# A change to a kernel

A Trainium2 kernel in raw Bass. Each change is traced through the code before it is run; then its result is given, and at the end why.

## The inputs

From the reference program:

~~~python
kernel_name = 'mk_adaln_ffn_d2_seqx_r8_8e9ffb'
~~~

The reference program's inputs, by name, type and shape:

~~~text
x: float32 [128, 32, 128]
cond_8: float32 [128, 8]
L0_cond_W_base: float32 [128, 128]
L0_cond_b_base: float32 [128]
L0_cond_As: float32 [8, 16, 128]
L0_cond_Bs: float32 [8, 128, 16]
L0_ffn_kernel: bfloat16 [128, 128]
L0_ffn_input_scale: float32 [1]
L0_ffn_kernel_scale: float32 [1]
L0_ffn_bias: bfloat16 [128]
L1_cond_weight: float32 [8, 128, 128]
L1_cond_mask: float32 [128, 128]
L1_cond_bias: float32 [128]
L1_ffn_ln1_g: float32 [128]
L1_ffn_ln1_b: float32 [128]
L1_ffn_ln2_g: float32 [128]
L1_ffn_ln2_b: float32 [128]
L1_ffn_wq: float32 [128, 128]
L1_ffn_bq: float32 [128]
L1_ffn_wk: float32 [128, 128]
L1_ffn_bk: float32 [128]
L1_ffn_wv: float32 [128, 128]
L1_ffn_bv: float32 [128]
L1_ffn_wo: float32 [128, 128]
L1_ffn_bo: float32 [128]
L1_ffn_gate_w: float32 [128, 8]
L1_ffn_gate_b: float32 [8]
L1_ffn_w1: float32 [8, 128, 512]
L1_ffn_b1: float32 [8, 512]
L1_ffn_w2: float32 [8, 512, 128]
L1_ffn_b2: float32 [8, 128]
~~~

## The kernel

This version passes the check below. Parts that the changes do not touch are left out, as marked.

~~~python
from contextlib import ExitStack
import numpy as np
import concourse.bass as bass
from concourse import mybir
F32 = mybir.dt.float32
BF16 = mybir.dt.bfloat16
U32 = mybir.dt.uint32
ALU = mybir.AluOpType
ACT = mybir.ActivationFunctionType
AX = mybir.AxisListType
P = 128
B, S, H = 128, 32, 128
N_TOK = B * S
G = 8
R = 16
LORA_SCALE = 2.0
NH, D = 16, 8
E, F = 8, 512
EPS = 1e-5
CHUNK = 512
NC = N_TOK // CHUNK
CB = CHUNK // S
NG = CHUNK // P
GB = P // S
HQ = 4
NI = H // 32
FB = F // P
ROW = 2 * H + 1
REGION = N_TOK + P
NT = (N_TOK + E * (P - 1)) // P
SNAP = 6
NT1 = SNAP * (CHUNK // P) - (E - 1)
NT2 = NT - NT1
NF1, NF2 = -(-NT1 // 4), -(-NT2 // 4)
NEARLY = 2
PAD_ID = 65536
FP8_MAX_IN = 464.0
F32_MAX = 3.4028234e38
MIX_BANK = (1, 2, 1, 3)
FIRST_STEPS, FIRST_PAIR = 24, 19
SECOND_STEPS, SECOND_PAIR = 20, 15
SETUP_STEPS = 13
W1_WIDTH = F + FB + H
NDMA = 8
# ... lines 45 to 57 stand in the diff
    ctx = ExitStack()
# ... lines 59 to 65 stand in the diff
            wo_mm xp ln2 rstd2 nmr2 hn2 resid tr2 hn2_t gate_mm pick rank_mm ids ids_cast slot scattered
            sched1 sched2 pads rows_in0 rows_in1 rows_in2 rows_in3 w1_in0 w1_in1 w1_in2 w1_in3 w1_copy t_tr t_xt mid_mm relu_a relu_v out_mm
            tiles_tr1 tiles_tr2 res fin stored0 stored1 stored2 stored3 held_pe held_dve held_pool""".split()
        sem = {n: ctx.enter_context(nc.semaphore(n)) for n in names}
        def wait(eng, name, value):
            if isinstance(value, int) and value <= 0:
                return
            eng.wait_ge(sem[name], value)
        def wait_turn(eng, name, s, u, turns):
            wait(eng, f"{name}{u}", (16 // turns) * (s - u) + 16)
        def hold(eng, name):
            eng.sem_inc(sem[name], 1)
        pk = [sb(f"pack{n}_sb", [P, w]) for n, w in enumerate(WIDTH)]
        col = {}
        for n, part in enumerate(PACK):
            at = 0
            for name, w in part:
                col[name] = pk[n][:, at:at + w]
                at += w
        k8_in = sb("k8_in", [P, H], BF16)
        bias8_in = sb("bias8_in", [P, 1], BF16)
        k8f = sb("k8f", [P, H])
        k8_magic = sb("k8_magic", [P, H])
        k8_guard = sb("k8_guard", [P, H])
        k8 = sb("k8", [P, H], BF16)
        bias8f = sb("bias8f", [P, 1])
        r_in = sb("r_in", [P, 1])
        r_k = sb("r_k", [P, 1])
        s_out = sb("s_out", [P, 1])
        bk_mask = sb("bk_mask", [P, HQ])
        minus_half = sb("minus_half", [P, NG])
        ones_b = sb("ones_b", [P, P], BF16)
        upper_b = sb("upper_b", [P, P], BF16)
        pad = sb("pad", [P, ROW])
# ... lines 100 to 173 left out
        so = ctx.enter_context(nc.psum_tensor("so", [P, 4, 512], F32))
        dn = [ctx.enter_context(nc.psum_tensor(f"d{n}", [P, 512], F32)) for n in range(4)]
# ... lines 176 to 180 left out
        def gates(m):
            return dn[3] if isinstance(m, int) and m >= NC - 2 else dn[0]
        def turned_back(j):
            return dn[3] if isinstance(j, int) and j == NC - 1 else dn[1]
        def heads_out(h):
            return so[:, :, :].rearrange("p b (g h s) -> p (b g) h s", g=NG, h=HQ)[:, :, h, :]
        def setup_dve(dve):
            done = sem["setup"]
# ... lines 189 to 198 left out
        def setup_k8_dve(dve):
            done = sem["setup"]
            dve.wait_ge(sem["in8"], 32)
            dve.tensor_scalar(k8f[:, :], k8_in[:, :], r_k[:, 0:1], None, ALU.mult).then_inc(done, 1)
            dve.wait_ge(done, 7)
            dve.tensor_scalar(k8_magic[:, :].bitcast(U32), k8f[:, :].bitcast(U32), 0x7F800000, None,
                              ALU.bitwise_and).then_inc(done, 1)
            dve.tensor_scalar(k8_guard[:, :], k8f[:, :], F32_MAX / FP8_MAX_IN, 0.0, ALU.mult,
                              ALU.mult).then_inc(done, 1)
            dve.wait_ge(done, 9)
            dve.tensor_scalar(k8_magic[:, :], k8_magic[:, :], 2.0 ** -6, 1.5 * 2.0 ** 20, ALU.max,
                              ALU.mult).then_inc(done, 1)
            dve.wait_ge(done, 10)
            dve.tensor_tensor(k8_magic[:, :], k8_magic[:, :], k8_guard[:, :], ALU.add).then_inc(done, 1)
            dve.wait_ge(done, 11)
            dve.tensor_tensor(k8f[:, :], k8f[:, :], k8_magic[:, :], ALU.add).then_inc(done, 1)
            dve.wait_ge(done, 12)
            dve.tensor_tensor(k8[:, :], k8f[:, :], k8_magic[:, :], ALU.subtract).then_inc(done, 1)
            dve.wait_ge(done, 13)
        def setup2_dve(dve):
            done = sem["setup2"]
# ... lines 220 to 226 left out
        def split_dve(dve, n, bias, count):
            done = sem["split"]
# ... lines 229 to 239 left out
        def split_mix_dve(dve):
            dve.memset(sel_b[:, :], 0.0).then_inc(sem["sel"], 1)
            dve.wait_ge(sem["sel"], 1)
            for u in range(3):
                dve.memset(sel_b[32 * u:32 * u + 1, :], 1.0).then_inc(sem["sel"], 1)
            split_dve(dve, 0, col["mix_bias"], 0)
        def split_out_dve(dve):
            dve.wait_ge(sem["bias_mm"], 1)
            dve.tensor_tensor(bo2[:, :], so[:, 0, 0:H], col["bo"], ALU.add).then_inc(sem["setup2"], 1)
            dve.wait_ge(sem["setup2"], 5)
# ... lines 250 to 262 left out
        def bank_mid(s, k):
            n = 0 if k < 3 else 2
            return dn[n][:, (k % 3) * P:(k % 3 + 1) * P] if side(s) == 0 else so[:, n, (k % 3) * P:(k % 3 + 1) * P]
        def bank_turn(s):
            return dn[1][:, 0:P] if side(s) == 0 else so[:, 1, 0:P]
        def bank_out(s):
            n = 2 if s < NT1 else 3
            return dn[n][:, P:P + H] if side(s) == 0 else so[:, n, P:P + H]
# ... lines 271 to 277 left out
        def pad_rows(eng, e):
            eng.wait_ge(sem["consts"], 10)
# ... lines 280 to 282 left out
        def moe_sp(sp):
            expert = expert_words(sp)
            def load_rows(s):
                u = s % 4
                table, n = (rows1_u, s) if s < NT1 else (rows2_u, s - NT1)
                row = sp.value_load(table[0:1, n:n + 1], min_val=0, max_val=E * REGION)
                wait(sp, "res", s - 3)
                wait(sp, "t_tr", s - 3)
                wait(sp, f"stored{u}", 4 * (s - u) - 16)
                sp.dma_start(rin[s % 8][:, :], routed[bass.ds(row, P), :]).then_inc(sem[f"rows_in{u}"], 16)
            def load_w1(s):
                u = s % 4
                wait(sp, "res", s - 3)
                wait(sp, "mid_mm", s - 3)
                wait(sp, "relu_a", 3 * (s - 3))
                wait(sp, "relu_v", s - 3)
                sp.dma_start(w1s[u][:, :], w1[bass.ds(expert(s) * P, P), :]).then_inc(sem[f"w1_in{u}"], 16)
            sp.wait_ge(sem["sched1"], FIRST_STEPS)
            sp.wait_ge(sem["scattered"], 16 * NG * SNAP)
            for s in range(NT1):
# ... lines 303 to 305 left out
                if s >= NT1 - E // 2:
                    pad_rows(sp, s - (NT1 - E // 2))
            sp.wait_ge(sem["sched2"], SECOND_STEPS)
            sp.wait_ge(sem["pads"], 16 * (E + 1))
            sp.wait_ge(sem["scattered"], 16 * NG * NC)
            for s in range(NT1, NT):
                load_rows(s)
        def moe_pe(pe):
# ... lines 314 to 322 left out
            def hidden(s):
# ... lines 324 to 332 left out
                for k in range(FB):
# ... lines 334 to 336 left out
                    mm = pe.matmul(bank_mid(s, k), w1s[s % 4][:, k * P:(k + 1) * P], xt[s % 2][:, :], start=True, stop=True)
                mm.then_inc(sem["mid_mm"], 1)
            def output(s):
# ... lines 340 to 346 left out
                for k in range(FB):
                    mm = pe.matmul(bank_out(s), mid[s % 2][:, k, :], col["w2"][:, bass.ds(e * F + k * H, H)],
                                   start=(k == 0), stop=(k == FB - 1))
                mm.then_inc(sem["out_mm"], 1)
# ... lines 351 to 357 left out
        def pairs_pe(pe, bank, name):
            for k in range(2):
                mm = pe.transpose(bank[0:1, k * P:(k + 1) * P], sched["pair"][:, k:k + 1], col["ident"])
            mm.then_inc(sem[name], 1)
# ... lines 362 to 379 left out
        def tables_dve(dve):
# ... lines 381 to 418 left out
            def first_b():
                wait(dve, "tiles_tr1", 1)
                packed(link1, dn[2], rows1_u, eights1_u, t["fours1"], NT1, NF1)
# ... lines 422 to 435 left out
            def second_b():
                wait(dve, "tiles_tr2", 1)
                packed(link2, dn[3], rows2_u, eights2_u, t["fours"], NT2, NF2)
# ... lines 439 to 504 left out
                u = s % 4
                wait_turn(pool, "rows_in", s, u, 4)
                wait(pool, "t_tr", s + 1)
                weights(pool, s)
                wait(pool, "fin", s - 3)
                hold(pool, "held_pool")
                pool.tensor_tensor(res[u][:, :], rin[s % 8][:, H:2 * H], w1s[u][:, F + FB:], ALU.add).then_inc(sem["res"], 1)
            def store(s):
                u = s % 4
                wait(pool, "res", s + 1)
                wait(pool, "fin", s + 1)
                hold(pool, "held_pool")
                pool.indirect_dma_start(out, bass.IndirectOffsetOnAxis(rin[s % 8][:, 2 * H:ROW].bitcast(U32), 0), ob[u][:, :], None,
                                        bounds_check=N_TOK - 1, oob_is_err=False).then_inc(sem[f"stored{u}"], 16)
            def step(s):
                if not ends(s) and not ends(s + 1):
                    residual(s + 2)
                store(s)
            return residual, store, step
        block = ctx.enter_context(nc.Block())
        def run(eng, iteration, between=None):
            iteration(0, None, None, None, 0)
            if between:
                between(eng)
            iteration(1, 0, None, None, 1)
            iteration(2, 1, 0, None, 0)
            loops = (NC - 3) // 2
            with eng.Fori(0, loops) as i:
                for u in range(2):
                    m = 2 * i + u
                    iteration(m + 3, m + 2, m + 1, m, (u + 1) % 2)
            for m in range(2 * loops, NC):
                iteration(*(c if c < NC else None for c in (m + 3, m + 2, m + 1)), m, (m + 1) % 2)
        @block.sync
# ... lines 539 to 551 stand in the diff
            run(sp, iteration)
            sp.wait_ge(sem["consts"], 10)
            sp.dma_start(routed[E * REGION:E * REGION + P, :], pad[:, :]).then_inc(sem["pads"], 16)
            moe_sp(sp)
        @block.tensor
        def _(pe):
            turn, hidden, output, step = moe_pe(pe)
            def late(m):
                return isinstance(m, int) and m >= NC - 2
# ... lines 561 to 567 stand in the diff
                return pe.matmul(bank[:, :], sel_b[0:96, :], b3[0:96, n, :].unsqueeze(1).to_broadcast([96, NG, H]),
                                 start=True, stop=False, skip_group_check=True)
            def scores(j, blocks):
                for g in range(NG):
                    for b in range(GB):
                        for i in blocks:
                            f = slice(32 * i, 32 * i + 32)
                            mm = pe.matmul(so[32 * b:32 * b + 32, i, g * P:(g + 1) * P],
                                           qt[f, (g * GB + b) * S:(g * GB + b + 1) * S],
                                           kx[f, g * GB + b, :, :].rearrange("p h s -> p (h s)"),
                                           start=True, stop=True, tile_position=(32 * i, 32 * b))
                            if (g, b) == (NG - 1, GB - 1):
                                mm.then_inc(sem["s_mm"], 1)
            def values(groups_of):
                for g in groups_of:
                    for b in range(GB):
                        f = slice(32 * b, 32 * b + 32)
                        for i in range(NI):
                            mm = pe.matmul(so[32 * i:32 * i + 32, b, g * P:(g + 1) * P],
                                           v[f, g, 32 * i:32 * i + 32], pt[f, i, g * P:(g + 1) * P],
                                           start=True, stop=True, tile_position=(32 * b, 32 * i))
                return mm
            def coded(a, n):
                wait(pe, "q8", 2 * (a + 1))
                wait(pe, "wb_out", 4 * a + 2)
                if n is not None:
                    wait(pe, "hn_t", n + 1)
                if isinstance(a, int) and a == 0:
                    pe.wait_ge(sem["setup"], SETUP_STEPS)
                pe.matmul(dn[2][:, :], k8[:, :], q8[:, :], start=True, stop=True).then_inc(sem["y_mm"], 1)
            def iteration(a, n, j, m, p):
                q = 1 - p
                if a is not None:
                    wait_turn(pe, "x_in", a, p, 2)
                    wait(pe, "q_out", a - 1)
                    pe.matmul(dn[0][:, :], col["lora_a"], xb[:, p, :], start=True, stop=True).then_inc(sem["h_mm"], 1)
                if m is not None:
                    wait(pe, "rcx", m + 1)
                    wait(pe, "kx_out", HQ * min(m + 2, NC) if isinstance(m, int) else HQ * (m + 2))
                    if isinstance(m, int) and m == NC - 1:
                        wait(pe, "slot", 5 * m)
                    for g in range(NG):
                        mm = pe.transpose(turned_back(m)[:, g * P:(g + 1) * P],
                                          rc[:, g * NH:(g + 1) * NH, :].rearrange("p h d -> p (h d)"), col["ident"])
                    mm.then_inc(sem["rt_mm"], 1)
                if a is not None:
                    wait(pe, "y_out", a)
                    pe.matmul(dn[2][:, :], col["w_base"], xb[:, p, :], start=True, stop=False)
                if m is not None:
                    wait(pe, "v_out", m + 2 if not isinstance(m, int) else min(m + 2, NC))
                    wait(pe, "hn2_t", m)
                    if isinstance(m, int) and m == 0:
                        pe.wait_ge(sem["split"], 6)
                    if isinstance(m, int) and m == NC - 1:
                        wait(pe, "o_t", m + 1)
                    bias(dn[3], 1)
                    wait(pe, "o_t", m + 1)
                    for g in range(NG):
                        mm = pe.matmul(dn[3][:, g * P:(g + 1) * P], o_t[:, g, :, :].rearrange("p b s -> p (b s)"),
                                       col["wo"], start=False, stop=(g == NG - 1), skip_group_check=True)
                    mm.then_inc(sem["wo_mm"], 1)
                if a is not None:
                    wait(pe, "hs", a + 1)
                    pe.matmul(dn[2][:, :], col["lora_b"], hs[:, :], start=False, stop=True).then_inc(sem["u_mm"], 1)
# ... lines 632 to 639 left out
                if n is not None:
                    wait(pe, "hs", a + 1 if a is not None else NC)
                    wait(pe, "q_out", n)
                    if isinstance(n, int) and n == 0:
                        pe.wait_ge(sem["split"], 3)
                        pe.wait_ge(sem["sel"], 4)
                    bias(dn[0], 0)
                    wait(pe, "x1", n + 1)
                    wait(pe, "wb_out", 4 * (n + 1))
                    for g in range(NG):
                        for b in range(GB):
                            c = g * GB + b
                            mm = pe.matmul(dn[0][32 * b:32 * b + 32, g * P:(g + 1) * P],
                                           x1[:, q, c * S:(c + 1) * S], wb[:, c, :], start=False,
                                           stop=(c == CB - 1), skip_group_check=True)
                    mm.then_inc(sem["z_mm"], 1)
                if a is not None:
                    wait(pe, "ybd", a + 1)
                    wait(pe, "wb_out", 4 * a)
                    if m is not None:
                        wait(pe, "o_t", m + 1)
                    elif n is not None:
                        wait(pe, "kx_out", HQ * n)
                    pe.wait_ge(sem["mix_masked"], 1)
                    mix(a, 0)
                if j is not None:
                    wait(pe, "o_t", j)
                    wait(pe, "q_out", j + 1)
                    wait(pe, "kx_out", HQ * (j + 1))
                    if isinstance(j, int) and j == 0:
                        pe.wait_ge(sem["setup2"], 5)
                    hold(pe, "held_pe")
                    scores(j, range(0, 2))
                    scores(j, range(2, NI))
                if a is not None:
                    wait(pe, "u_out", a + 1)
                    mix(a, 1)
                if m is not None:
                    wait(pe, "hn2", NG * (m + 1))
                    wait(pe, "xp", m + 1)
                    for g in range(NG):
                        mm = pe.transpose(dn[3][:, g * P:(g + 1) * P], rows[:, g, 0:H], col["ident"])
# ... lines 682 to 687 stand in the diff
                if late(m) and m == NC - 1:
                    step(4)
                if m is not None:
                    wait(pe, "hn2_t", m + 1)
                    if n is not None:
                        wait(pe, "z", n + 1)
                    else:
                        wait(pe, "slot", 5 * m)
                    for g in range(NG):
                        mm = pe.matmul(gates(m)[:, g * E:(g + 1) * E], hn2_t[:, g * P:(g + 1) * P], col["gate_w"],
                                       start=True, stop=True)
                    mm.then_inc(sem["gate_mm"], 1)
                if a is not None:
                    if m is not None:
                        wait(pe, "hn2_t", m + 1)
                    elif n is not None:
                        wait(pe, "v_out", n)
                    mix(a, 3)
                if late(m) and m == NC - 1:
                    step(5)
                if n is not None:
                    wait(pe, "hn", NG * (n + 1))
                    wait(pe, "wb_out", 4 * a + 2 if a is not None else 4 * NC)
                    wait(pe, "y_out", a if a is not None else NC)
                    for g in range(NG):
                        mm = pe.transpose(dn[2][:, g * P:(g + 1) * P], hn[:, g * P:(g + 1) * P], col["ident"])
                    mm.then_inc(sem["hn_tr"], 1)
                if m is not None:
                    wait(pe, "pick", 6 * (m + 1))
                    pe.matmul(gates(m)[:, 64:64 + NG * E], upper_b[:, :], oh_b[:, :, :].rearrange("p g e -> p (g e)"),
                              start=True, stop=False, skip_group_check=True)
                    for g in range(NG):
                        mm = pe.matmul(gates(m)[:, 64 + (g + 1) * E:64 + (NG + 1) * E].rearrange("p (g e) -> p g e", e=E),
                                       ones_b[:, :], oh_b[:, g, :].unsqueeze(1).to_broadcast([P, NG - g, E]),
                                       start=False, stop=(g == NG - 1), skip_group_check=True)
                    mm.then_inc(sem["rank_mm"], 1)
                if late(m) and m == NC - 2:
# ... lines 725 to 727 left out
                    pairs_pe(pe, dn[2], "tiles_tr1")
                if n is not None:
                    wait(pe, "hn_t", n + 1)
                    wait(pe, "wb_out", 4 * a + 3 if a is not None else 4 * NC)
                    pe.matmul(dn[1][:, :], col["wk"], hn_t[:, :], start=True, stop=True).then_inc(sem["qkv_mm"], 1)
# ... lines 733 to 736 left out
                    for g in range(NG):
                        mm = pe.transpose(dn[3][:, g * P:(g + 1) * P], x1[:, q, g * P:(g + 1) * P], col["ident"])
                    mm.then_inc(sem["x1_tr"], 1)
# ... lines 740 to 748 left out
                if n is not None:
                    if m is not None:
                        wait(pe, "slot", 5 * m + 2)
                    pe.matmul(dn[0][:, :], col["wq"], hn_t[:, :], start=True, stop=True).then_inc(sem["qkv_mm"], 1)
                if a is not None and not (isinstance(a, int) and a == 0):
                    coded(a, n)
                if n is not None:
                    wait(pe, "x1_tok", n + 1)
                    for g in range(NG):
                        mm = pe.matmul(dn[3][:, g * P:(g + 1) * P], hn_t[:, g * P:(g + 1) * P], col["wv"],
                                       start=True, stop=True)
                    mm.then_inc(sem["qkv_mm"], 1)
                if isinstance(a, int) and a == 1:
                    pe.wait_ge(sem["setup2"], 1)
                    pe.matmul(so[:, 0, 0:H], bv_b[:, :], col["wo"], start=True, stop=True).then_inc(sem["bias_mm"], 1)
                if late(m) and m == NC - 2:
                    pe.wait_ge(sem["in3"], 16)
                    output(0)
            pe.wait_ge(sem["in0"], 16)
            run(pe, iteration)
            for s in range(6, 10):
                step(s)
            wait(pe, "sched2", SECOND_PAIR)
            pairs_pe(pe, dn[3], "tiles_tr2")
            for s in range(10, NT1):
                step(s)
            turn(NT1)
            hidden(NT1)
            turn(NT1 + 1)
            for s in range(NT1, NT):
                step(s)
        @block.scalar
        def _(act):
            normed, relu, step = moe_act(act)
            def exponentials(j, blocks):
                for i in blocks:
                    wait(act, "ssub", NI * j + i + 1)
                    act.activation(pr[:, i, :], pr[:, i, :], ACT.Exp, scale=float(D) ** -0.5).then_inc(sem["sexp"], 1)
            def mix_out(a, k):
                wait(act, "wb_mm", 4 * a + k + 1)
                wait(act, "z_mm", a)
                act.activation(wb[:, :, 32 * k:32 * k + 32].rearrange("p b (u o) -> p b u o", u=2),
                               dn[MIX_BANK[k]][:, :].rearrange("p (u o b) -> p b u o", u=2, o=16),
                               ACT.Copy).then_inc(sem["wb_out"], 1)
            def masked(h):
                act.activation(kx[:, :, h, :], dn[1][:, :].rearrange("p (b s) -> p b s", s=S), ACT.Identity,
                               bias=bk_mask[:, h:h + 1], scale=col["mask_h"][:, h:h + 1]).then_inc(sem["kx_out"], 1)
            def coded(a):
                wait(act, "y_mm", a + 1)
                wait(act, "yb2", a)
# ... lines 799 to 804 stand in the diff
            def iteration(a, n, j, m, p):
                q = 1 - p
                last = isinstance(m, int) and m == NC - 1
                if a is not None:
                    wait(act, "u_mm", a + 1)
                    act.activation(ub[:, :], dn[2][:, :], ACT.Identity, bias=col["b_base"]).then_inc(sem["u_out"], 1)
                    wait(act, "u_out", a + 1)
                    wait(act, "pow2", a)
                    wait(act, "guard", a)
                    act.activation(uv[:, :], ub[:, :], ACT.Copy, scale=r_in[:, 0:1]).then_inc(sem["uv"], 1)
                    wait(act, "gv", a)
                    act.activation(uvs[:, :], ub[:, :], ACT.Copy, scale=r_in20[:, 0:1]).then_inc(sem["uvs"], 1)
                    mix_out(a, 0)
                if n is not None:
                    wait(act, "ln1", 2 * NG * n + NG)
                    wait(act, "xp", n - 1)
                    act.activation(z[:, q, :], dn[0][:, :], ACT.Copy).then_inc(sem["z"], 1)
                if last:
                    relu(1)
                    normed(2)
                    relu(2)
                    normed(3)
                    step(2)
                if m is not None:
                    wait(act, "nmr2", m + 1)
                    wait(act, "scattered", 16 * NG * m)
                    for g in range(NG):
                        act.activation(rows[:, g, 0:H], xp[:, g * P:(g + 1) * P], ACT.Identity,
                                       bias=nmr2[:, g:g + 1], scale=rs2[:, 1, g:g + 1]).then_inc(sem["hn2"], 1)
                if j is not None:
                    exponentials(j, range(0, 1))
                if a is not None:
                    mix_out(a, 1)
                if last:
                    step(3)
                if m is not None:
                    wait(act, "tr2", m + 1)
                    wait(act, "gate_mm", m)
                    act.activation(hn2_t[:, :], dn[3][:, :], ACT.Identity, bias=col["ln2_b"],
# ... lines 844 to 857 left out
                if isinstance(a, int) and a == 0:
                    coded(a)
                if n is not None:
                    wait(act, "hn_tr", n + 1)
                    wait(act, "qkv_mm", 3 * n)
                    act.activation(hn_t[:, :], dn[2][:, :], ACT.Identity, bias=col["ln1_b"],
# ... lines 864 to 869 left out
                    exponentials(j, range(3, NI))
                if n is not None:
                    wait(act, "qkv_mm", 3 * n + 1)
                    wait(act, "s_mm", NI * n)
                    for h in range(2):
                        masked(h)
                    wait(act, "x1_tr", n + 1)
                    wait(act, "resid", n - 1)
                    act.activation(x1_tok[:, q, :], dn[3][:, :], ACT.Copy).then_inc(sem["x1_tok"], 1)
                    for h in range(2, HQ):
                        masked(h)
                if j is not None:
                    wait(act, "pv_mm", j + 1)
                    wait(act, "o_t", j)
                    act.activation(acc[:, :, :], heads_out(0), ACT.Copy,
                                   scale=col["mask_h"][:, 0:1]).then_inc(sem["diag0"], 1)
                if n is not None:
                    wait(act, "qkv_mm", 3 * n + 2)
                    act.activation(qt[:, :], dn[0][:, :], ACT.Identity, bias=col["bq"]).then_inc(sem["q_out"], 1)
                if j is not None:
                    wait(act, "recip", j + 1)
                    wait(act, "rt_mm", j)
                    act.activation(rc[:, :, :], r64[:, :].unsqueeze(2).to_broadcast([P, NG * NH, D]),
                                   ACT.Copy).then_inc(sem["rcx"], 1)
                if a is not None and not (isinstance(a, int) and a == 0):
                    coded(a)
                if isinstance(m, int) and m == NC - 2:
                    normed(0)
                    relu(0)
                    normed(1)
                if n is not None:
                    wait(act, "qkv_mm", 3 * n + 3)
                    wait(act, "pv_mm", n)
# ... lines 903 to 910 stand in the diff
                step(s)
                if s >= NT1 - E // 2 - 3 and s < NT1 - 3:
                    pad_rows(act, E // 2 + s - (NT1 - E // 2 - 3))
            normed(NT1)
            normed(NT1 + 1)
            relu(NT1)
            for s in range(NT1, NT):
                step(s)
        @block.vector
        def _(dve):
            setup_dve(dve)
            first_pair, first_b, second_a, second_b = tables_dve(dve)
            relu, finish, step = moe_dve(dve)
            def norm(stats, mean_var, src, signal, count):
                for g in range(NG):
                    dve.bn_stats(stats[:, g, :], src(g)).then_inc(sem[signal], 1)
                wait(dve, signal, 2 * NG * count + NG)
                hold(dve, "held_dve")
                for g in range(NG):
                    dve.bn_aggr(mean_var[:, g, :], stats[:, g, :]).then_inc(sem[signal], 1)
            def pick(m):
                sums, first, order = (gates(m)[:, 128 * u:128 * u + NG * E].rearrange("p (g e) -> p g e", e=E)
                                      for u in (1, 2, 3))
                wait(dve, "gate_mm", m + 1)
                dve.tensor_tensor(sums, gates(m)[:, 0:NG * E].rearrange("p (g e) -> p g e", e=E),
                                  over_groups(col["gate_b"]), ALU.add).then_inc(sem["pick"], 1)
                wait(dve, "pick", 6 * m + 1)
                dve.tensor_reduce(lmax[:, :], sums, AX.X, ALU.max).then_inc(sem["pick"], 1)
                wait(dve, "pick", 6 * m + 2)
                dve.tensor_tensor(first, sums, lmax[:, :].unsqueeze(2).to_broadcast([P, NG, E]),
                                  ALU.is_equal).then_inc(sem["pick"], 1)
                wait(dve, "pick", 6 * m + 3)
                dve.tensor_tensor(order, first, over_groups(col["rank8"]), ALU.mult).then_inc(sem["pick"], 1)
# ... lines 944 to 972 left out
                                  m16.unsqueeze(2).to_broadcast([P, NG * HQ, S]),
                                  ALU.subtract).then_inc(sem["ssub"], 1)
            def other_head(j, h):
                wait(dve, "diag", 3 * j + h - 1)
                dve.scalar_tensor_tensor(acc[:, :, :], heads_out(h), col["mask_h"][:, h:h + 1], acc[:, :, :],
                                         ALU.mult, ALU.add).then_inc(sem["diag"], 1)
            def turned(j, i):
                wait(dve, "sexp", NI * j + i + 1)
                wait(dve, "pv_mm", j)
                dve.transpose(pt[:, i, :], pr[:, i, :]).then_inc(sem["st"], 1)
            def adapted(a):
                wait(dve, "h_mm", a + 1)
                wait(dve, "u_mm", a)
                dve.tensor_tensor(hs[:, :].rearrange("p (b s) -> p b s", s=S),
                                  dn[0][:, :].rearrange("p (b s) -> p b s", s=S),
                                  col["lora_w"][:, bass.ds(a * CB, CB)].unsqueeze(2).to_broadcast([P, CB, S]),
                                  ALU.mult).then_inc(sem["hs"], 1)
            def power(a):
                wait(dve, "uv", a + 1)
                wait(dve, "q8", 2 * a)
                dve.tensor_scalar(magic[:, :].bitcast(U32), uv[:, :].bitcast(U32), 0x7F800000, 0x00400000,
                                  ALU.bitwise_and, ALU.bitwise_or).then_inc(sem["pow2"], 1)
            def eighth(a):
                wait(dve, "pow2", a + 1)
                wait(dve, "gv", a + 1)
                dve.scalar_tensor_tensor(gv[:, :], magic[:, :], 1.5 * 2.0 ** -6, gv[:, :], ALU.max,
                                         ALU.add).then_inc(sem["q8"], 1)
                wait(dve, "q8", 2 * a + 1)
                wait(dve, "y_mm", a)
                dve.scalar_tensor_tensor(q8[:, :], magic[:, :], 1.5 * 2.0 ** -6, gv[:, :], ALU.max,
                                         ALU.subtract).then_inc(sem["q8"], 1)
            def iteration(a, n, j, m, p):
                q = 1 - p
# ... lines 1006 to 1012 stand in the diff
                    wait(dve, "diag", 3 * (m + 1))
                    wait(dve, "rt_mm", m + 1)
                    wait(dve, "wo_mm", m)
                    dve.tensor_tensor(o_t[:, :, :, :].rearrange("p g b s -> p b g s"),
                                      acc[:, :, :].rearrange("p (b g) s -> p b g s", b=GB),
                                      turned_back(m)[:, :].rearrange("p (g b s) -> p b g s", g=NG, b=GB),
                                      ALU.mult).then_inc(sem["o_t"], 1)
                if last:
                    finish(0)
# ... lines 1022 to 1029 stand in the diff
                    wait(dve, "wo_mm", m + 1)
                    wait(dve, "z", m + 1)
                    wait(dve, "resid", m)
                    wait(dve, "hn2", NG * m)
                    dve.tensor_tensor(xp[:, :], dn[3][:, :], z[:, q, :], ALU.add).then_inc(sem["xp"], 1)
                    wait(dve, "xp", m + 1)
                    norm(bn2, mv2, lambda g: xp[:, g * P:(g + 1) * P], "ln2", m)
                if n is not None:
                    wait(dve, "z_mm", n + 1)
                    norm(bn, mv, lambda g: dn[0][:, g * P:(g + 1) * P], "ln1", n)
                if last:
                    relu(1)
                    finish(1)
                    relu(2)
                if m is not None:
                    wait(dve, "rstd2", 2 * (m + 1))
                    dve.scalar_tensor_tensor(nmr2[:, :], mv2[:, :, 0], -1.0, rs2[:, 1, :], ALU.mult,
                                             ALU.mult).then_inc(sem["nmr2"], 1)
                if last:
                    step(2)
# ... lines 1050 to 1055 stand in the diff
                    wait(dve, "rstd1", 2 * (n + 1))
                    dve.scalar_tensor_tensor(nmr[:, :], mv[:, :, 0], -1.0, rs[:, 1, :], ALU.mult,
                                             ALU.mult).then_inc(sem["nmr1"], 1)
                if j is not None:
                    shifted(j, 1)
                    turned(j, 0)
                    shifted(j, 2)
                if last:
                    step(4)
                if m is not None:
                    pick(m)
                if last:
                    step(5)
                if j is not None:
                    shifted(j, 3)
                if early:
                    first_pair()
                if j is not None:
                    turned(j, 1)
                    turned(j, 2)
                if m is not None:
                    rank(m, p)
                if j is not None:
                    turned(j, 3)
                if m is not None:
                    place(m)
                if early:
                    first_b()
                if a is not None:
                    eighth(a)
                if isinstance(a, int) and a == 1:
                    split_out_dve(dve)
                if j is not None:
# ... lines 1089 to 1113 left out
        def _(pool):
            pool.memset(minus_half[:, :], -0.5).then_inc(sem["consts"], 1)
            pool.memset(pad[:, 0:2 * H], 0.0).then_inc(sem["consts"], 1)
            pool.memset(pad[:, 2 * H:ROW].bitcast(U32), PAD_ID).then_inc(sem["consts"], 1)
            pool.memset(ybd[:, :, :], 0.0).then_inc(sem["consts"], 1)
            for n in range(4):
                pool.memset(sched[f"c{n}"][:, :], 0.0).then_inc(sem["consts"], 1)
            pool.memset(sched["fours"][:, :], 0.0).then_inc(sem["consts"], 1)
            pool.memset(sched["fours1"][:, :], 0.0).then_inc(sem["consts"], 1)
            pool.wait_ge(sem["consts"], 10)
# ... lines 1124 to 1130 left out
            def summed(j, half):
                e32 = pr[:, 2 * half:2 * half + 2, :].rearrange("p i (n s) -> p (i n) s", s=S)
                f = slice(32 * half, 32 * half + 32)
                wait(pool, "sexp", NI * j + 2 * half + 2)
                pool.tensor_tensor(t16[:, f, :], e32[:, :, 0:16], e32[:, :, 16:32], ALU.add).then_inc(sem["sums"], 1)
                wait(pool, "sums", 6 * j + 3 * half + 1)
                pool.tensor_tensor(t8[:, f, :], t16[:, f, 0:8], t16[:, f, 8:16], ALU.add).then_inc(sem["sums"], 1)
                wait(pool, "sums", 6 * j + 3 * half + 2)
                wait(pool, "rsum", j)
                pool.tensor_tensor(t4[:, f, :], t8[:, f, 0:4], t8[:, f, 4:8], ALU.add).then_inc(sem["sums"], 1)
            def iteration(a, n, j, m, p):
                q = 1 - p
                if isinstance(a, int) and a == 0:
                    pool.wait_ge(sem["in1"], 16)
                if a is not None:
                    wait(pool, "wb_mm", 4 * a)
                    hold(pool, "held_pool")
                    pool.tensor_tensor(ybd[:, :, :],
                                       col["y_rep"][:, bass.ds(a * CB, CB)].unsqueeze(1).to_broadcast([P, 16, CB]),
                                       col["mask_o"].unsqueeze(2).to_broadcast([P, 16, CB]),
                                       ALU.mult).then_inc(sem["ybd"], 1)
                if m is not None:
                    rstd(rs2, mv2, "rstd2", "ln2", m)
                    if isinstance(m, int) and m == SNAP:
# ... lines 1155 to 1178 left out
                early, last = (isinstance(m, int) and m == k for k in (NC - 2, NC - 1))
# ... lines 1180 to 1204 left out
                    wait(pool, "x1_tr", a - 1)
                    pool.tensor_tensor(x1[:, p, :], xb[:, p, :], yb2[:, :], ALU.add).then_inc(sem["x1"], 1)
            run(pool, iteration)
            store(6)
            for s in range(7, NT1):
                step(s)
            residual(NT1)
            residual(NT1 + 1)
            for s in range(NT1, NT):
                step(s)
            for u in range(4):
                pool.wait_ge(sem[f"stored{u}"], 16 * ((NT - u + 3) // 4))
def shape_constants():
    p = np.arange(P)
    c = {
        "ident": np.eye(P),
        "mask_o": (p[:, None] // G == np.arange(16)),
        "mask_h": (p[:, None] % 32 // D == np.arange(HQ)),
        "upper": (p[:, None] < p[None, :]),
        "ids": p[:, None] + P * np.arange(N_TOK // P),
        "region": np.broadcast_to(REGION * np.arange(E), (P, E)),
        "rank8": np.broadcast_to(E - np.arange(E), (P, E)),
        "tile_no": p[:, None],
        "tile_at": P * p[:, None],
        "octal": np.broadcast_to(8 ** (np.arange(4 * NF2) % 4), (P, 4 * NF2)),
        "expert_no": np.broadcast_to(np.arange(E), (P, E)),
    }
    return {k: np.ascontiguousarray(x, np.float32) for k, x in c.items()}
def kernel(**inputs):
    import concourse.bacc as bacc
    from concourse.bass_utils import run_bass_kernel_spmd
    a = {k: np.asarray(x) for k, x in inputs.items()}
    def rows(x):
# ... lines 1238 to 1243 stand in the diff
    parts = shape_constants() | {
        "lora_a": a["L0_cond_As"].reshape(P, H).T,
        "w_base": a["L0_cond_W_base"].T,
        "lora_b": a["L0_cond_Bs"].transpose(0, 2, 1).reshape(P, H),
        "lora_w": np.repeat(a["cond_8"].T, R, axis=0),
        "b_base": column(a["L0_cond_b_base"]),
# ... lines 1250 to 1257 stand in the diff
        "ln2_g": column(a["L1_ffn_ln2_g"]), "ln2_b": column(a["L1_ffn_ln2_b"]),
        "bq": column(a["L1_ffn_bq"]), "bk": column(a["L1_ffn_bk"]),
        "mix_bias": rows(a["L1_cond_bias"]), "bv": column(a["L1_ffn_bv"]), "bo": rows(a["L1_ffn_bo"]),
        "gate_b": rows(a["L1_ffn_gate_b"]),
# ... lines 1262 to 1268 stand in the diff
    arrays["kernel8"] = np.ascontiguousarray(a["L0_ffn_kernel"])
    arrays["bias8"] = np.ascontiguousarray(a["L0_ffn_bias"].reshape(P, 1))
    nc = bacc.Bacc("TRN2", target_bir_lowering=False, num_devices=1)
    dram = {name: nc.dram_tensor(name, x.shape, mybir.dt.from_np(x.dtype), kind="ExternalInput").ap()
            for name, x in arrays.items()}
    out = nc.dram_tensor("out", (N_TOK, H), F32, kind="ExternalOutput").ap()
    build(nc, dram["x_t"], [dram[f"pack{n}"] for n in range(len(PACK))], dram["w1"], dram["kernel8"], dram["bias8"], out)
    r = run_bass_kernel_spmd(nc, [arrays], core_ids=[0])
    return np.asarray(r.results[0]["out"]).reshape(B, S, H)
~~~

## The check

Each version is built for the chip and then run in the instruction-level simulator with its race detector on. The run must end, and the outputs must be finite and agree with the reference within bounds. A version can fail by a data race, a semaphore race, a deadlock, NaN or inf, wrong values, a read of memory that it has not written, or a refusal by the build. The simulator fills memory that was never written with NaN and refuses most reads of bytes that still belong to an earlier tile. The race detector takes semaphore waits and drains, with what follows from them, as order. Queue order serves between TensorE's matmuls and transposes, except in the row-tile case below; on another engine it does not order a compute instruction's write after an earlier compute instruction's read, whatever the distance. It also counts as data races, when nothing orders them, two engines on one PSUM bank and 32-partition quadrant, reads included; two matmuls from different row tiles of one tiling mode into one bank and quadrant; and two Pool instructions in which different Q7 cores both read or both write the same 16 partitions, the cores being counted from each operand's start partition. A wait on an engine's compute instruction covers its earlier compute instructions. Most reads of SBUF or PSUM bytes last written under another tensor's name are refused, padding included.

## Change 1, to the kernel above

~~~diff
--- before.py
+++ after.py
@@ -45,13 +45,14 @@
 PACK = [
     [("lora_a", H), ("w_base", H), ("lora_b", H), ("lora_w", B), ("b_base", 1), ("s_in", 1), ("s_k", 1),
      ("mix_bias", H)],
-    [("mask_o", 16), ("y_rep", B), ("mix_w", G * H), ("mix_mask", G * H)],
+    [("mask_o", 16), ("y_rep", B), ("mix_w0", G * H // 2), ("mix_mask0", G * H // 2)],
     [("ident", P), ("wq", H), ("wk", H), ("wv", H), ("wo", H), ("gate_w", E), ("ln1_g", 1), ("ln1_b", 1),
      ("ln2_g", 1), ("ln2_b", 1), ("bq", 1), ("bk", 1), ("mask_h", HQ), ("bv", 1), ("bo", H),
      ("gate_b", E), ("upper", P), ("ids", N_TOK // P), ("region", E), ("rank8", E), ("tile_no", 1),
      ("tile_at", 1), ("expert_no", E), ("octal", 4 * NF2)],
     [("w2", E * F)],
     [("w1b", E * W1_WIDTH)],
+    [("mix_w1", G * H // 2), ("mix_mask1", G * H // 2)],
 ]
 WIDTH = [sum(w for _, w in part) for part in PACK]
 def build(nc, x_t, packs, w1, kernel8, bias8, out):
@@ -59,7 +60,7 @@
     with ctx:
         def sb(name, shape, dt=F32):
             return ctx.enter_context(nc.sbuf_tensor(name, shape, dt))
-        names = """in0 in1 in2 in3 in4 in8 consts mix_masked setup setup2 split sel bias8_out bias_mm x_in0 x_in1
+        names = """in0 in1 in2 in3 in4 in5 in8 consts mix_masked setup setup2 split sel bias8_out bias_mm x_in0 x_in1
             h_mm hs u_mm u_out uv uvs pow2 guard gv q8 y_mm y_out yb2 x1 ybd wb_mm wb_out
             pieces z_mm x1_tr x1_tok z ln1 rstd1 nmr1 hn hn_tr hn_t qkv_mm q_out kx_out v_out
             s_mm smax ssub sexp st sums rsum recip rcx pv_mm rt_mm diag0 diag o_t
@@ -539,13 +540,15 @@
         def _(sp):
             sp.dma_start(pk[0][:, :], packs[0]).then_inc(sem["in0"], 16)
             sp.dma_start(xb[:, 0, :], x_t[:, 0:CHUNK]).then_inc(sem["x_in0"], 16)
+            sp.dma_start(pk[1][:, :], packs[1]).then_inc(sem["in1"], 16)
+            sp.dma_start(pk[5][:, :], packs[5]).then_inc(sem["in5"], 16)
             sp.dma_start(k8_in[:, :], kernel8).then_inc(sem["in8"], 16)
             sp.dma_start(bias8_in[:, :], bias8).then_inc(sem["in8"], 16)
             def iteration(a, n, j, m, p):
                 if a is not None and not (isinstance(a, int) and a == 0):
                     wait(sp, "x1", a - 1)
                     sp.dma_start(xb[:, p, :], x_t[:, bass.ds(a * CHUNK, CHUNK)]).then_inc(sem[f"x_in{p}"], 16)
-                if isinstance(a, int) and a < 3:
+                if isinstance(a, int) and 0 < a < 3:
                     sp.dma_start(pk[a + 1][:, :], packs[a + 1]).then_inc(sem[f"in{a + 1}"], 16)
                 if isinstance(a, int) and a == NC - 1:
                     sp.dma_start(pk[4][:, :], packs[4]).then_inc(sem["in4"], 16)
@@ -561,7 +564,7 @@
             def mix(a, k):
                 for u in range(2):
                     blk = 2 * k + u
-                    mm = pe.matmul(dn[MIX_BANK[k]][:, u * 256:(u + 1) * 256], col["mix_w"][:, blk * P:(blk + 1) * P],
+                    mm = pe.matmul(dn[MIX_BANK[k]][:, u * 256:(u + 1) * 256], col[f"mix_w{k // 2}"][:, (blk % 4) * P:(blk % 4 + 1) * P],
                                    ybd[:, :, :].rearrange("p o b -> p (o b)"), start=True, stop=True)
                 mm.then_inc(sem["wb_mm"], 1)
             def bias(bank, n):
@@ -682,6 +685,7 @@
                     mm.then_inc(sem["tr2"], 1)
                 if a is not None:
                     wait(pe, "wb_out", 4 * a + 1)
+                    pe.wait_ge(sem["mix_masked"], 2)
                     mix(a, 2)
                 if isinstance(a, int) and a == 0:
                     coded(a, n)
@@ -799,6 +803,8 @@
                 act.activation(yb[:, :], dn[2][:, :], ACT.Copy, scale=s_out[:, 0:1]).then_inc(sem["y_out"], 1)
                 wait(act, "y_out", a + 1)
                 if isinstance(a, int) and a == 0:
+                    act.wait_ge(sem["in8"], 32)
+                    act.activation(bias8f[:, :], bias8_in[:, :], ACT.Copy).then_inc(sem["bias8_out"], 1)
                     act.wait_ge(sem["bias8_out"], 1)
                 wait(act, "x1", a)
                 act.activation(yb2[:, :], yb[:, :], ACT.Identity, bias=bias8f[:, 0:1]).then_inc(sem["yb2"], 1)
@@ -903,8 +909,6 @@
                     act.activation(v[:, :, :], groups(dn[3][:, :]), ACT.Copy).then_inc(sem["v_out"], 1)
             def between(act):
                 act.wait_ge(sem["setup2"], 4)
-            act.wait_ge(sem["in8"], 32)
-            act.activation(bias8f[:, :], bias8_in[:, :], ACT.Copy).then_inc(sem["bias8_out"], 1)
             act.wait_ge(sem["setup"], 6)
             run(act, iteration, between)
             for s in range(4, NT1):
@@ -1006,7 +1010,6 @@
                 early, last = (isinstance(m, int) and m == k for k in (NC - 2, NC - 1))
                 if isinstance(a, int) and a == 0:
                     split_mix_dve(dve)
-                    setup_k8_dve(dve)
                 if m is not None:
                     other_head(m, 3)
                 if m is not None:
@@ -1022,8 +1025,10 @@
                 if a is not None:
                     adapted(a)
                 if isinstance(a, int) and a == 0:
-                    dve.wait_ge(sem["in1"], 16)
-                    dve.tensor_tensor(col["mix_w"], col["mix_w"], col["mix_mask"], ALU.mult).then_inc(sem["mix_masked"], 1)
+                    for n, landed in enumerate(("in1", "in5")):
+                        dve.wait_ge(sem[landed], 16)
+                        w = col[f"mix_w{n}"]
+                        dve.tensor_tensor(w, w, col[f"mix_mask{n}"], ALU.mult).then_inc(sem["mix_masked"], 1)
                 if isinstance(a, int) and a == 1:
                     setup2_dve(dve)
                 if m is not None:
@@ -1050,6 +1055,8 @@
                     step(3)
                 if a is not None:
                     power(a)
+                if isinstance(a, int) and a == 0:
+                    setup_k8_dve(dve)
                 if j is not None:
                     shifted(j, 0)
                 if n is not None:
@@ -1238,6 +1245,8 @@
         return np.broadcast_to(x.reshape(1, -1), (P, x.size))
     def column(x):
         return x.reshape(P, 1)
+    mix_w = a["L1_cond_weight"].reshape(G, 8, 16, H).transpose(2, 0, 1, 3).reshape(P, G * H)
+    mix_mask = np.repeat(a["L1_cond_mask"].reshape(8, 16, H).transpose(1, 0, 2), G, axis=0).reshape(P, G * H)
     w1 = a["L1_ffn_w1"].transpose(1, 0, 2)
     b1 = a["L1_ffn_b1"].reshape(E, FB, P).transpose(2, 0, 1)
     b2 = np.broadcast_to(a["L1_ffn_b2"], (P, E, H))
@@ -1250,8 +1259,8 @@
         "s_in": rows(a["L0_ffn_input_scale"]),
         "s_k": rows(a["L0_ffn_kernel_scale"]),
         "y_rep": np.tile(a["cond_8"].T, (16, 1)),
-        "mix_w": a["L1_cond_weight"].reshape(G, 8, 16, H).transpose(2, 0, 1, 3).reshape(P, G * H),
-        "mix_mask": np.repeat(a["L1_cond_mask"].reshape(8, 16, H).transpose(1, 0, 2), G, axis=0).reshape(P, G * H),
+        "mix_w0": mix_w[:, 0:G * H // 2], "mix_mask0": mix_mask[:, 0:G * H // 2],
+        "mix_w1": mix_w[:, G * H // 2:], "mix_mask1": mix_mask[:, G * H // 2:],
         "wq": a["L1_ffn_wq"], "wk": a["L1_ffn_wk"], "wv": a["L1_ffn_wv"], "wo": a["L1_ffn_wo"],
         "gate_w": a["L1_ffn_gate_w"],
         "ln1_g": column(a["L1_ffn_ln1_g"]), "ln1_b": column(a["L1_ffn_ln1_b"]),
@@ -1262,7 +1271,7 @@
         "w2": a["L1_ffn_w2"].reshape(E, FB, P, H).transpose(2, 0, 1, 3).reshape(P, E * F),
     }
     arrays = {f"pack{n}": np.ascontiguousarray(np.concatenate([parts[name] for name, _ in part], axis=1))
-              for n, part in enumerate(PACK[:4])}
+              for n, part in enumerate(PACK) if n != 4}
     arrays["w1"] = np.ascontiguousarray(np.concatenate([w1, b1, b2], axis=2).transpose(1, 0, 2)).reshape(E * P, W1_WIDTH)
     arrays["pack4"] = np.ascontiguousarray(arrays["w1"].reshape(E, P, W1_WIDTH).transpose(1, 0, 2)).reshape(P, E * W1_WIDTH)
     arrays["x_t"] = np.ascontiguousarray(a["x"].reshape(N_TOK, H).T)
~~~

### Trace

1. The diff, in its order.
 - `PACK`: `mix_w` and `mix_mask` (1024 wide each) become halves of 512. Halves 0 stay in `pk[1]`, halves 1 go to a new `pk[5]`.
 - Names: semaphore `in5` is added.
 - SP: `pk[1]` and `pk[5]` load before the loop on `in1` and `in5`. The in-loop load is limited to `0 < a < 3`.
 - PE `mix`: reads `mix_w{k // 2}` at block `blk % 4`. A wait `mix_masked >= 2` comes before `mix(a, 2)`.
 - ACT: the `bias8f` copy and its `in8` wait move into `coded(0)`.
 - DVE: `setup_k8_dve` moves from the start of iteration 0 to after `power(a)`.
 - DVE: the masking multiply becomes a loop `for n, landed in enumerate(("in1", "in5"))` over two halves.
 - Host: `mix_w` and `mix_mask` become locals, the dictionary gets halves, and `arrays` takes every part but number 4.

2. Host and space. `pk[1]` was 16 + 128 + 1024 + 1024 = 2192 columns. It is now 16 + 128 + 512 + 512 = 1168, and `pk[5]` is 1024, so the sum is 2192 again and space does not grow. `range(len(PACK))` asks for `pack0` to `pack5`. The comprehension makes 0, 1, 2, 3 and 5, and `pack4` has its own line. All names exist.

3. SP loads. Before, a = 0, 1, 2 loaded `pk[1]`, `pk[2]`, `pk[3]`. Now `pk[1]` is loaded once before the loop, a = 1 loads `pk[2]`, and a = 2 loads `pk[3]`. Is `in1` raised twice? No: `0 < a` excludes a = 0. `in1` and `in5` each reach 16 once, so the wait for 16 means the whole transfer landed.

4. PE `mix` indices. k = 0 gives blk 0, 1, and k = 1 gives blk 2, 3, in half 0 at columns 0..511. k = 2 gives blk 4, 5, taken as 0, 1 in half 1, and k = 3 gives 6, 7, taken as 2, 3. Each maps to the old column less 512, so the products are the same. Does half 1 get read before it is masked? `mix(a, 0)` and `mix(a, 1)` need only half 0, behind `mix_masked >= 1`. `mix(a, 2)` follows `mix_masked >= 2`, and `mix(a, 3)` comes later on PE. That closes.

5. ACT `coded(0)`. The copy into `bias8f` follows `act.wait_ge(sem["in8"], 32)`, both small loads together. The next line waits `bias8_out >= 1` before `yb2` reads `bias8f`. Does any earlier ACT read need the removed wait? `r_in` and `s_out` come under `setup >= 6`, which stays before `run`. This closes.

6. DVE masking, operands. `w` is both output and first input, the other input lies in the same tensor on the same partitions, and both inputs start at partition 0, so the operands are legal. The loop, however, sits inside `def iteration(a, n, j, m, p)`. What does its target `n` do to the parameter `n`? In Python it is the same local variable, and a `for` statement leaves its last value behind.

7. First trip by hand. `run` calls `iteration(0, None, None, None, 0)`, so a = 0, n = None. The `a == 0` branch runs the loop with n = 0 (`in1`) and n = 1 (`in5`). After it n = 1. `setup2_dve` is skipped because a is not 1, and the `m` block is skipped. Then comes

 `if n is not None:`
 `wait(dve, "z_mm", n + 1)`

 With n = 1 the block is taken, and DVE waits for `z_mm >= 2`. In the version before the change n stayed None here and the block was skipped.

8. Can `z_mm` reach 2? Only PE raises it, once per iteration whose own `n` is not None. PE has a separate function and an unaltered n. In iteration 0 PE's n is None, so nothing is raised there. PE's iteration 1 (a = 1, n = 0) would raise it to 1, and iteration 2 to 2. On the way PE's iteration 1 meets `wait(pe, "hs", a + 1)`, that is `hs >= 2`. `hs` is raised by `adapted` on DVE: once in DVE iteration 0, before the stuck wait, and next in DVE iteration 1, which is never reached.

9. PE does not even leave iteration 0. Its `coded(0, None)` waits `q8 >= 2`. `q8` comes from `eighth(0)` on DVE, later in iteration 0 than the stuck wait. The same `coded` waits `setup >= 13`, whose steps 7 to 13 come from `setup_k8_dve`, now also behind it. The cycle is DVE on `z_mm`, and PE on `q8`, `setup` and later `hs`, all of which DVE must raise. No other engine raises any of them in the printed lines.

10. The moved `setup_k8_dve` by itself. In its new place it would follow `power(0)`, which needs `uv >= 1`. ACT makes `uv` after `setup >= 6`, which `setup_dve` must already have given, since `setup_k8_dve` starts from a count of 6 (it waits 7 after one increment). The new order alone adds no cycle: PE needs `setup >= 13` only in `coded(0)`. The placement is sound on its own.

11. Does something else fail earlier than the stall? The code that the false n = 1 would trace in iteration 0 is legal to build: `norm` for `ln1` with count 1, then `rstd1 >= 4` for `nmr1`. The extra increments of `ln1` and `nmr1` would break later counts, but the wait on `z_mm` comes before all of them, so they never execute. Before the stall, the accesses are loads, `adapted(0)`, the masked products and the first mixes, all covered by the waits in steps 3 to 5.

12. Weighing. The overwritten loop variable is certain on every schedule and strikes in the first DVE iteration. DVE would wait for a count that PE can make only after DVE goes on. The count mismatches behind it are never met. The forecast is a hang, seen by the simulator as no engine being able to advance.

Verdict before the run: it deadlocks (chance of passing: 2 in 100).

### Result

The version deadlocked.

~~~text
DeadlockException: Deadlock detected!
simulate(): machine quiescent with 11 timeline(s) still parked — deadlock:
  Core 0: DVE waits for PE, PE waits for DVE.
  The program has branches, so an instruction said to be still to come may never run.
  Core 0: DVE is stuck at I-5237 (BNStats, kernel.py:930): z_mm (Sem135) is 0 and must be >= 2. PE I-974 (Matmult, kernel.py:655) would add 1, but comes 25 instructions after I-943, where PE is stuck; 5 more instructions would add to it.
  Core 0: PE is stuck at I-943 (EventSemaphore, just before kernel.py:600): q8 (Sem126) is 0 and must be >= 2. DVE I-5267 (TensorScalarPtr, kernel.py:1002) would add 1, but comes 20 instructions after I-5237, where DVE is stuck; 11 more instructions would add to it.
  Core 0: ACT is stuck at I-4315 (Activation, kernel.py:803): y_mm (Sem127) is 0 and must be >= 1. PE I-944 (Matmult, kernel.py:600) would add 1, but comes 1 instruction after I-943, where PE is stuck; 5 more instructions would add to it.
  Core 0: PL is stuck at I-6957 (TensorTensor, kernel.py:1213): yb2 (Sem129) is 0 and m
~~~

## Trying a fix

Step 7 found it: the masking loop's target `n` overwrites the parameter. The message's DVE stop at `z_mm`, 0 where 2 is needed, is `n + 1` with the leftover 1; PE's `q8 >= 2` and ACT's `y_mm >= 1` are the knock-on waits of step 9.

~~~diff
--- before.py
+++ after.py
@@ -1026,8 +1026,8 @@
                     adapted(a)
                 if isinstance(a, int) and a == 0:
-                    for n, landed in enumerate(("in1", "in5")):
+                    for half, landed in enumerate(("in1", "in5")):
                         dve.wait_ge(sem[landed], 16)
-                        w = col[f"mix_w{n}"]
-                        dve.tensor_tensor(w, w, col[f"mix_mask{n}"], ALU.mult).then_inc(sem["mix_masked"], 1)
+                        w = col[f"mix_w{half}"]
+                        dve.tensor_tensor(w, w, col[f"mix_mask{half}"], ALU.mult).then_inc(sem["mix_masked"], 1)
                 if isinstance(a, int) and a == 1:
                     setup2_dve(dve)
~~~

With the target named `half`, `n` stays None in DVE's iteration 0, so the `ln1` and `nmr1` blocks are skipped and DVE goes on to `setup_k8_dve` and `eighth(0)`, which release PE. No count or space changes. The remaining risk is a second fault in the moved `setup_k8_dve` or the moved `bias8f` copy that the stall hid; their printed waits look complete, so a pass is likely. Chance of passing: 93 in 100.

The patched version passed the check.

The pass confirms that the renamed target removes the stall and shows no second fault behind it; the patched version was not run on a chip. The patch cures the fault and gives up nothing of the change: the split loads, the moved `setup_k8_dve` and the moved `bias8f` copy stay, though no run tested them singly. "the knock-on waits of step 9" is too wide: step 9 names `q8`, not `y_mm`. "No count or space changes" leaves out that the rename also takes the extra increments of `ln1` and `nmr1` of step 11 out of DVE's iteration 0.

## Why change 1 failed

The deciding rule is Python's: a `for` target inside `def iteration(a, n, j, m, p)` is an ordinary local of that function and keeps its last value. Before the change the masking was a single multiply with no loop, so nothing in these lines rebound `n`.

A chip would hang too (not run), because the emitted waits themselves form the cycle. The Trainium skill's page on debugging hangs lists an unsatisfiable set of semaphore waits as a cause.

The trace in hindsight. The forecast of a hang was right, and steps 6 and 7 decided it; step 9 named the PE wait that the message prints.

Step 11 is false in "all covered by the waits in steps 3 to 5". `adapted(0)` is ordered by `wait(dve, "h_mm", a + 1)`, which none of those steps mentions. `split_mix_dve` and ACT's work on `ub` and `uv` also run before the stall and are not in its list.

Step 10 infers the count of 6 from `dve.wait_ge(done, 7)`, since most of `setup_dve` is left out. The patched version keeps the moved `setup_k8_dve`, the split loads and the moved `bias8f` copy, and its pass settles those doubts for the check.

To carry over. When a loop is added inside a function that emits instructions by iteration, compare its target names with the function's parameters and other locals, and trace every later use of a reused name. One engine's copy of an index can otherwise part from the others and ask for a count that can come only after that engine goes on.
